# A change to a kernel

A Trainium2 kernel in raw Bass. Each change is traced through the code before it is run; then its result is given, and at the end why.

## The inputs

From the reference program:

~~~python
kernel_name = 'mk_seq_preln_d1_jaxref_r8_4e3b61'
~~~

The reference program's inputs, by name, type and shape:

~~~text
L0_attn_in_seq: float32 [16, 256, 128]
L0_attn_t_k: float32 [128, 128]
L0_attn_t_v: float32 [128, 128]
L0_attn_t_q: float32 [128, 128]
L0_attn_W1: float32 [32, 128]
L0_attn_b1: float32 [32]
L0_attn_W2: float32 [128, 32]
L0_attn_b2: float32 [128]
L0_ffn_attn_norm_w: float32 [128]
L0_ffn_ffn_norm_w: float32 [128]
L0_ffn_qkv_w: float32 [128, 1536]
L0_ffn_qkv_b: float32 [1536]
L0_ffn_proj_w: float32 [1024, 128]
L0_ffn_proj_b: float32 [128]
L0_ffn_attn_sink: float32 [16]
L0_ffn_gate_w: float32 [128, 32]
L0_ffn_gate_b: float32 [32]
L0_ffn_W_up: float32 [32, 128, 256]
L0_ffn_W_down: float32 [32, 128, 128]
~~~

## The kernel

This version passes the check below. Parts that the changes do not touch are left out, as marked.

~~~python
from contextlib import ExitStack
import concourse.bass as bass
import concourse.mybir as mybir
F32 = mybir.dt.float32
BF16 = mybir.dt.bfloat16
I32 = mybir.dt.int32
U32 = mybir.dt.uint32
ALU = mybir.AluOpType
ACT = mybir.ActivationFunctionType
AX = mybir.AxisListType
P = 128
SEQS, TOK, D = 16, 256, 128
TPS = TOK // P
TILES = SEQS * TPS
HID = 32
LR = 0.001
GRAD_SCALE = -LR * 2.0 / (TOK * D)
HEADS, KV, DH = 16, 4, 64
PAIRS = HEADS // 2
HALF = DH // 2
QKV = (HEADS + 2 * KV) * DH
UNITS = 12
CHUNKS = 3 * TPS
EXPERTS, TOPK, DFF = 32, 4, 128
EPS = 1e-5
TINY = 1e-30
INV_SQRT_2PI = 0.3989422804014327
REGION = SEQS * TOK + P
MAX_TILES = 160
GROUP = 4
GROUPS = MAX_TILES // GROUP
TAIL = MAX_TILES - SEQS * TOK * TOPK // P
ROWS = EXPERTS * REGION + TAIL * P
def tiles(ap):
    return ap.rearrange("p (t d) -> p t d", t=TPS)
def hold(eng, sem, value, held):
    eng.wait_ge(sem, value)
    eng.sem_inc(held, 1)
def after(eng, sem, value):
    if not isinstance(value, int) or value > 0:
        eng.wait_ge(sem, value)
def pair_heads(p):
    g2, j = p // 4, p % 4
    return (2 * g2) * 4 + j, (2 * g2 + 1) * 4 + j
def unit(u):
    j, kind = u // 3, u % 3
    if kind < 2:
        p = 2 * j + kind
        return [p], True, slice(2 * p, 2 * p + 2)
    return [2 * j, 2 * j + 1], False, slice(4 * j, 4 * j + 4)
def program(nc, a, out):
    with ExitStack() as ctx:
        def sb(name, shape, dt=F32):
            return ctx.enter_context(nc.sbuf_tensor(name, shape, dt))
        m = {"nc": nc, "a": a, "out": out}
        m["x"] = sb("x_all", [P, TILES, D])
        m["ident"] = sb("ident_sb", [P, P])
# ... lines 58 to 60 left out
        m["before"] = sb("before_bf", [P, P], BF16)
# ... lines 62 to 66 left out
        m["norms"] = sb("norms_sb", [P, 2])
# ... lines 68 to 72 left out
        m["masksum"] = sb("masksum", [P, EXPERTS], BF16)
# ... lines 74 to 76 left out
        m["slots"] = sb("slots_all", [P, TILES, TOPK])
# ... lines 78 to 82 left out
        m["xs"] = nc.dram_tensor("expert_rows", [ROWS, D], F32, kind="Internal").ap()
        m["ys"] = nc.dram_tensor("expert_out", [MAX_TILES * P, D], F32, kind="Internal").ap()
        for n in ("attn_loaded", "moe_loaded", "tail_zeroed"):
            m[n] = ctx.enter_context(nc.semaphore(n))
# ... lines 87 to 91 left out
ATTN_LOADS, MOE_LOADS = 4, 2
def prepare(m):
    nc, a = m["nc"], m["a"]
    with ExitStack() as ctx:
        def sb(name, shape, dt=F32):
            return ctx.enter_context(nc.sbuf_tensor(name, shape, dt))
        def sem(name):
            return ctx.enter_context(nc.semaphore(name))
        NB = QKV + D + EXPERTS
# ... lines 101 to 131 left out
        def _(sp):
            for dst, src in small + [(m["gate"][:], a["gate"])]:
                sp.dma_start(dst, src).then_inc(loaded, 16)
            for dst, src in attn:
                sp.dma_start(dst, src).then_inc(m["attn_loaded"], 16)
            for dst, src in moe:
                sp.dma_start(dst, src).then_inc(m["moe_loaded"], 16)
            sp.wait_ge(filled, 1)
            for j in range(TAIL):
                row = EXPERTS * REGION + j * P
                sp.dma_start(m["xs"][row:row + P, :], m["zeros"][:]).then_inc(m["tail_zeroed"], 16)
            sp.wait_ge(loaded, 16 * (len(small) + 1))
        @block.gpsimd
        def _(pool):
            nc.gpsimd.memset(m["zeros"][:], 0.0).then_inc(filled, 1)
            nc.gpsimd.memset(m["neghalf"][:], -0.5)
            nc.gpsimd.memset(m["ones_bf"][:], 1.0)
            nc.gpsimd.memset(m["masksum"][:], 0.0)
# ... lines 150 to 152 left out
            def step(ins):
                n[0] += 1
                ins.then_inc(step_done, 1)
                v.wait_ge(step_done, n[0])
            v.wait_ge(loaded, 16 * (len(small) + 1))
            V.tensor_copy(m["ident_bf"][:], m["ident"][:])
            V.tensor_copy(m["before"][:], before_f[:])
# ... lines 160 to 170 left out
                step(V.tensor_scalar(pick[:], part[:], m["ident"][0:3, r:r + 1], None, ALU.mult))
                step(V.tensor_tensor(m["bias3"][:], m["bias3"][:], pick[:], ALU.add))
                src, dst = dst, src
def layers(m):
    nc, x, ident = m["nc"], m["x"], m["ident"]
    fast, fast2, b1 = m["fast"], m["fast2"], m["b1"]
    with ExitStack() as ctx:
        def sb(name, shape, dt=F32):
            return ctx.enter_context(nc.sbuf_tensor("l_" + name, shape, dt))
        def ps(name):
            return ctx.enter_context(nc.psum_tensor("l_" + name, [P, 512], F32))
# ... lines 182 to 195 left out
        qT = sb("qT", [P, 2, PAIRS, TOK])
        kpad = sb("kpad", [P, 2, 2, 2, TOK])
        vv = sb("vv", [P, 2, TPS, KV * DH])
        mx, nm, es, sums, rec = (sb(n, [P, 2, 4]) for n in "mx nm es sums rec".split())
        prob, probT = sb("prob", [P, 2, 512]), sb("probT", [P, 2, 512])
        yT = sb("yT", [P, 2, PAIRS, TOK])
        xx, x2, x2sq, h2 = (sb(n, [P, TPS, D]) for n in "xx x2 x2sq h2".split())
        ss, h2T = sb("ss", [P, TPS]), sb("h2T", [P, TOK])
        glog, top, idx = sb("glog", [P, TPS, EXPERTS]), sb("top", [P, TPS, 8]), sb("idx", [P, TPS, 8], U32)
        idxf, ntop, wsum = sb("idxf", [P, TPS, 8]), sb("ntop", [P, TPS]), sb("wsum", [P, TPS])
        wexp, wrec = sb("wexp", [P, TPS, TOPK]), sb("wrec", [P, TPS])
        hot, prod = sb("hot", [P, TPS, TOPK, EXPERTS]), sb("prod", [P, TPS, TOPK, EXPERTS])
        picked, place = sb("picked", [P, TPS, EXPERTS], BF16), sb("place", [P, TPS, EXPERTS])
        slotf, slot = sb("slotf", [P, TPS, TOPK]), sb("slot", [P, TPS * TOPK], U32)
        score = [ps(f"score{i}") for i in range(3)]
        turned = [ps(f"turned{i}") for i in range(2)]
        side_q, side_f, side_g = ps("side_q"), ps("side_f"), ps("side_g")
        names = (
            "ready stat0 rs0 xn xT_ps xT z_ps zT a_ps aT az_ps a_tok z expo gelu tanh slope apdf sloped "
            "rT_ps rT hr_ps h r dh_ps da g_ps w out_ps x1 "
            "stat small norms hn hn_ps hT qkv_ps cos sin added qk_ps qk_out v_out "
            "s_ps mx nm es_in exped den rec normed t_ps probT y_ps yT "
            "proj_ps xx x2 ss rms2 h2 h2_ps h2T gate_ps glog top w_in wexp wrec idx idxf hot picked rank_ps "
            "place prod slotf slot sent x_sum held_v held_p").split()
        s = {n: ctx.enter_context(nc.semaphore("l_" + n)) for n in names}
        block = ctx.enter_context(nc.Block())
        FIRST, LAST = 4, SEQS - 3
        def live(k):
            return not isinstance(k, int) or 0 <= k < SEQS
        def run(eng, iteration):
            for n in range(FIRST):
                iteration(n, n % 2)
            with eng.Fori(0, (LAST + 1 - FIRST) // 2) as j:
                for par in range(2):
                    iteration(j * 2 + (FIRST + par), par)
            for n in range(LAST + 1, SEQS + 4):
                iteration(n, n % 2)
        def tile_of(q, t):
            return bass.ds(q * TPS + t, 1)
        def at_unit(n, par, u):
            A, p = n - 3, (par + 1) % 2
            if u >= UNITS:
                A, p, u = A + 1, 1 - p, u - UNITS
            elif u < 0:
                A, p, u = A - 1, 1 - p, u + UNITS
            return A, p, u, A * UNITS + (u + 1)
        @block.tensor
        def _(pe):
            mm, tr = nc.tensor.matmul, nc.tensor.transpose
            def bias(dst, c0, c1):
                mm(dst, m["ones_bf"][0:3, :], m["bias3"][:, c0:c1], start=True, stop=False)
# ... lines 247 to 268 left out
            def turn_probs(n, par, u):
                A, ap, u, done = at_unit(n, par, u)
                if not live(A):
                    return
                after(pe, s["yT"], done - 2)
                pe.wait_ge(s["normed"], done)
                for k in range(4):
                    ins = tr(turned[u % 2][:, k * P:(k + 1) * P], prob[:, u % 2, k * P:(k + 1) * P], ident[:])
                ins.then_inc(s["t_ps"], 1)
# ... lines 278 to 294 left out
            def x_turn(n, par):
                F = n
                if not live(F):
                    return
                after(pe, s["hT"], n - 1)
                pe.wait_ge(s["xn"], F * TPS + TPS)
                for t in range(TPS):
                    ins = tr(side_f[:, t * P:(t + 1) * P], xn[:, t, :], ident[:])
                ins.then_inc(s["xT_ps"], 1)
            def z_products(n, par):
                F, O = n, n - 1
                if not (live(F) or live(O)):
                    return
                if live(F):
                    pe.wait_ge(s["xT"], F + 1)
                    ins = mm(side_f[:, 0:TOK], m["tkT"][:], xnT[:, par, :], start=True, stop=True)
                else:
                    pe.wait_ge(s["hT"], O)
                if live(O):
                    ins = mm(side_f[:, TOK:], m["tqT"][:], xnT[:, 1 - par, :], start=True, stop=True)
                ins.then_inc(s["z_ps"], 1)
            def a_products(n, par):
                F, O = n, n - 1
                if not (live(F) or live(O)):
                    return
                pe.wait_ge(s["zT"], n + 1)
                after(pe, s["w"], 3 * n)
                if live(F):
                    ins = mm(side_f[0:HID, 0:TOK], fast[:, 0:HID], zT[:, 0, :], start=True, stop=True)
                if live(O):
                    ins = mm(side_f[0:HID, TOK:], fast[:, 0:HID], zT[:, 1, :], start=True, stop=True)
                ins.then_inc(s["a_ps"], 1)
            def z_rows(n, par):
                F = n
                if not live(F):
                    return
                pe.wait_ge(s["aT"], n + 1)
                for t in range(TPS):
                    mm(side_f[:, P + t * P:P + (t + 1) * P], xnT[:, par, t * P:(t + 1) * P], m["tkT"][:],
                       start=True, stop=True)
                for t in range(TPS):
                    ins = tr(side_f[:, t * HID:(t + 1) * HID], aT[:, 0, t * P:(t + 1) * P], ident[0:HID, 0:HID])
                ins.then_inc(s["az_ps"], 1)
            def residual_cols(n, par):
                F = n
                if not live(F):
                    return
                pe.wait_ge(s["a_tok"], F + 1)
                pe.wait_ge(s["z"], F + 1)
                mm(side_f[:, 0:TOK], dkvT[:], xnT[:, par, :], start=True, stop=False)
                pe.wait_ge(s["gelu"], n + 1)
                mm(side_f[:, 0:TOK], fast2[:], hT2[:, 0, :], start=False, stop=True).then_inc(s["rT_ps"], 1)
            def residual_rows(n, par):
                F = n
# ... lines 349 to 359 left out
            def hidden_grad(n, par):
                F = n
                if not live(F):
                    return
                pe.wait_ge(s["h"], F + 1)
                pe.wait_ge(s["r"], F + 1)
                for t in range(TPS):
                    ins = mm(side_f[:, t * HID:(t + 1) * HID], rT[:, t * P:(t + 1) * P], fast[:, HID:],
                             start=True, stop=True)
                ins.then_inc(s["dh_ps"], 1)
            def output(n, par):
                O = n - 1
                if not live(O):
                    return
                after(pe, s["da"], n + 1 if live(n) else 0)
                if not live(n):
                    pe.wait_ge(s["gelu"], n + 1)
                for t in range(TPS):
                    dst, tok = side_f[:, t * P:(t + 1) * P], slice(t * P, (t + 1) * P)
                    mm(dst, xnT[:, 1 - par, tok], m["tqT"][:], start=True, stop=False)
                    ins = mm(dst, hT2[:, 1, tok], fast2[:], start=False, stop=True)
                ins.then_inc(s["out_ps"], 1)
            def gradients(n, par):
                F, B = n, n - 4
                if not live(F):
                    return
                pe.wait_ge(s["da"], F + 1)
                after(pe, s["place"], 3 * (B + 1))
                for t in range(TPS):
                    mm(side_g[:, HID:2 * HID], r[:, t, :], h[:, t, 0:HID], start=(t == 0), stop=(t == TPS - 1))
                for t in range(TPS):
                    mm(side_g[0:HID + 1, P:2 * P], h[:, t, :], r[:, t, :], start=(t == 0), stop=(t == TPS - 1))
                for t in range(TPS):
                    mm(side_g[:, 0:HID], z[:, t, :], da[:, t, :], start=(t == 0), stop=(t == TPS - 1))
                for t in range(TPS):
                    ins = mm(side_g[0:HID, 2 * P:2 * P + 1], da[:, t, :], h[:, t, HID:HID + 1],
                             start=(t == 0), stop=(t == TPS - 1))
                ins.then_inc(s["g_ps"], 1)
            def norm_turn(n, par):
                O = n - 1
                if not live(O):
                    return
                pe.wait_ge(s["x1"], O + 1)
                pe.wait_ge(s["hn"], O * TPS + TPS)
                for t in range(TPS):
                    ins = tr(side_f[:, t * P:(t + 1) * P], hn[:, t, :], ident[:])
                ins.then_inc(s["hn_ps"], 1)
            def qkv(n, par, c):
                N = n - 2
                if not live(N):
                    return
                t, part = c % 2, (2, 0, 1)[c // 2]
                if c == 0:
                    pe.wait_ge(s["hT"], N + 1)
                after(pe, s["qk_out"], N * CHUNKS + c)
                bias(side_q[:], part * 512, (part + 1) * 512)
                mm(side_q[:], hT[:, t * P:(t + 1) * P], m["wqkv"][:, part * 512:(part + 1) * 512],
                   start=False, stop=True).then_inc(s["qkv_ps"], 1)
            def qk_turn(n, par, c):
                N = n - 2
                if not live(N):
                    return
                if c < 2:
                    pe.wait_ge(s["v_out"], N * TPS + c + 1)
                pe.wait_ge(s["added"], N * CHUNKS + c + 1)
                for k in range(2 if c < 2 else 4):
                    ins = tr(side_q[:, k * P:(k + 1) * P], t_cos[:, k * P:(k + 1) * P], ident[:])
                ins.then_inc(s["qk_ps"], 1)
            def project(n, par, t):
                B = n - 4
                cols = slice(t * P, (t + 1) * P)
                bias(side_g[:, cols], QKV, QKV + D)
                for p in range(PAIRS):
                    ins = mm(side_g[:, cols], yT[:, par, p, cols], m["wproj"][:, p, :], start=False,
                             stop=(p == PAIRS - 1))
                ins.then_inc(s["proj_ps"], 1)
            def project_second(n, par):
                B = n - 4
                if not live(B):
                    return
                after(pe, s["w"], 3 * (n if live(n - 1) else 0))
                pe.wait_ge(s["yT"], B * UNITS + UNITS - 1)
                project(n, par, 1)
            def project_first(n, par):
                B = n - 4
                if not live(B):
                    return
                pe.wait_ge(s["yT"], B * UNITS + UNITS)
                project(n, par, 0)
            def h2_turn(n, par):
                B = n - 4
                if not live(B):
                    return
                pe.wait_ge(s["h2"], B * TPS + TPS)
                for t in range(TPS):
                    ins = tr(side_g[:, t * P:(t + 1) * P], h2[:, t, :], ident[:])
                ins.then_inc(s["h2_ps"], 1)
            def gate(n, par):
                B = n - 4
                if not live(B):
                    return
                pe.wait_ge(s["h2T"], B + 1)
                for t in range(TPS):
                    cols = slice(t * EXPERTS, (t + 1) * EXPERTS)
                    bias(side_g[:, cols], QKV + D, QKV + D + EXPERTS)
                    ins = mm(side_g[:, cols], h2T[:, t * P:(t + 1) * P], m["gate"][:], start=False, stop=True)
                ins.then_inc(s["gate_ps"], 1)
            def ranks(n, par):
                B = n - 4
                if not live(B):
                    return
                pe.wait_ge(s["picked"], B * TPS + TPS)
                for t in range(TPS):
                    cols = slice(t * EXPERTS, (t + 1) * EXPERTS)
                    mm(side_g[:, cols], m["ones_bf"][:], m["masksum"][:], start=True, stop=False)
                    if t == 1:
                        mm(side_g[:, cols], m["ones_bf"][:], picked[:, 0, :], start=False, stop=False)
                    ins = mm(side_g[:, cols], m["before"][:], picked[:, t, :], start=False, stop=True)
                ins.then_inc(s["rank_ps"], 1)
# ... lines 479 to 481 left out
            def iteration(n, par):
                for u in range(UNITS):
                    scores(n, par, u + 2)
                    if u % 2 == 0:
                        qkv(n, par, u // 2)
                    values(n, par, u - 1)
                    if u % 2 == 1:
                        qk_turn(n, par, u // 2)
                    for stage in side.get(u, []):
                        stage(n, par)
                    turn_probs(n, par, u)
            pe.wait_ge(s["ready"], 4)
            pe.wait_ge(m["attn_loaded"], ATTN_LOADS * 16)
            run(pe, iteration)
        @block.vector
        def _(v):
            V = nc.vector
            def softmax(n, par, u):
                A, ap, u0, done = at_unit(n, par, u)
                A1, ap1, u1, done1 = at_unit(n, par, u + 1)
                if live(A):
                    cols = unit(u0)[2]
                    b, w = u0 % 2, cols.stop - cols.start
                    v.wait_ge(s["exped"], done)
                    V.tensor_tensor(sums[:, b, 0:w], sums[:, b, 0:w], es[:, b, 0:w], ALU.add).then_inc(s["den"], 1)
                if live(A1):
                    cols1 = unit(u1)[2]
                    b1_, w1 = u1 % 2, cols1.stop - cols1.start
                    sink = m["negsink"][:, cols1]
                    v.wait_ge(s["s_ps"], done1)
                    V.tensor_reduce(mx[:, b1_, 0:w1], score[u1 % 3][:].rearrange("p (h k) -> p h k", h=w1), AX.X,
                                    ALU.max).then_inc(s["mx"], 1)
                if live(A):
                    v.wait_ge(s["den"], done)
                    V.reciprocal(rec[:, b, 0:w], sums[:, b, 0:w]).then_inc(s["rec"], 1)
                if live(A1):
                    v.wait_ge(s["mx"], done1)
                    V.scalar_tensor_tensor(out=nm[:, b1_, 0:w1], in0=mx[:, b1_, 0:w1], scalar=-0.125, in1=sink,
                                           op0=ALU.mult, op1=ALU.min).then_inc(s["nm"], 1)
                if live(A):
                    v.wait_ge(s["rec"], done)
                    k = 512 // w
                    for j in range(w):
                        ins = V.tensor_scalar(prob[:, b, j * k:(j + 1) * k], prob[:, b, j * k:(j + 1) * k],
                                              rec[:, b, j:j + 1], None, ALU.mult)
                    ins.then_inc(s["normed"], 1)
                if live(A1):
                    v.wait_ge(s["nm"], done1)
                    V.tensor_tensor(es[:, b1_, 0:w1], nm[:, b1_, 0:w1], sink, ALU.subtract).then_inc(s["es_in"], 1)
            def x_norm(n, par):
                F = n + 1
                if not live(F):
                    return
                after(v, s["xT_ps"], F)
                for t in range(TPS):
                    V.tensor_scalar(xn[:, t, :], x[:, tile_of(F, t), :].squeeze(1), mv0[:, tile_of(F, t), 0],
                                    rstd0[:, tile_of(F, t)], ALU.subtract, ALU.mult).then_inc(s["xn"], 1)
            def a_bias(n, par):
                F, O = n, n - 1
                if not (live(F) or live(O)):
                    return
                lo, hi = (0 if live(F) else TOK), (512 if live(O) else TOK)
                v.wait_ge(s["a_ps"], n + 1)
                V.tensor_scalar(aT[:].rearrange("p a t -> p (a t)")[:, lo:hi], side_f[0:HID, lo:hi], b1[:], TINY,
                                ALU.add, ALU.add).then_inc(s["aT"], 1)
            def a_rows(n, par):
                F = n
                if not live(F):
                    return
                v.wait_ge(s["az_ps"], F + 1)
                V.tensor_copy(a_tok[:], tiles(side_f[:, 0:TPS * HID])).then_inc(s["a_tok"], 1)
                V.tensor_copy(z[:], tiles(side_f[:, P:P + TOK])).then_inc(s["z"], 1)
                v.wait_ge(s["a_tok"], F + 1)
                V.scalar_tensor_tensor(out=expo[:], in0=a_tok[:], scalar=0.25, in1=a_tok[:],
                                       op0=ALU.mult, op1=ALU.mult).then_inc(s["expo"], 1)
                V.reciprocal(inv[:], a_tok[:]).then_inc(s["slope"], 1)
            def slope_pdf(n, par):
                F = n
# ... lines 560 to 571 left out
            def slope_cdf(n, par):
                F = n
                if not live(F):
                    return
                v.wait_ge(s["hr_ps"], F + 1)
                V.tensor_copy(h[:], tiles(side_f[:, 0:TPS * (HID + 1)])).then_inc(s["h"], 1)
                V.tensor_copy(r[:], tiles(side_f[:, P:P + TOK])).then_inc(s["r"], 1)
                v.wait_ge(s["h"], F + 1)
                V.tensor_tensor(cdf[:], inv[:], h[:, :, 0:HID], ALU.mult).then_inc(s["slope"], 1)
                v.wait_ge(s["apdf"], F + 1)
                v.wait_ge(s["slope"], 6 * F + 6)
                V.tensor_tensor(cdf[:], cdf[:], apdf[:], ALU.add).then_inc(s["sloped"], 1)
            def hidden_grad(n, par):
                F = n
                if not live(F):
                    return
                v.wait_ge(s["sloped"], F + 1)
                v.wait_ge(s["dh_ps"], F + 1)
                V.tensor_tensor(da[:], tiles(side_f[:, 0:TPS * HID]), cdf[:], ALU.mult).then_inc(s["da"], 1)
            def output(n, par):
                O = n - 1
# ... lines 593 to 603 left out
            def normed_rows(n, par):
                O = n - 1
                if not live(O):
                    return
                v.wait_ge(s["norms"], O + 1)
                for t in range(TPS):
                    V.tensor_scalar(hn[:, t, :], x[:, tile_of(O, t), :].squeeze(1), mv[:, t, 0:1], rms[:, t:t + 1],
                                    ALU.subtract, ALU.mult).then_inc(s["hn"], 1)
            def update(n, par):
                F = n - 1
                if not live(F):
                    return
                v.wait_ge(s["g_ps"], F + 1)
                V.scalar_tensor_tensor(out=fast[:], in0=side_g[:, 0:2 * HID], scalar=GRAD_SCALE, in1=fast[:],
                                       op0=ALU.mult, op1=ALU.add).then_inc(s["w"], 1)
                V.scalar_tensor_tensor(out=fast2[:], in0=side_g[0:HID + 1, P:2 * P], scalar=GRAD_SCALE,
                                       in1=fast2[:], op0=ALU.mult, op1=ALU.add).then_inc(s["w"], 1)
                V.scalar_tensor_tensor(out=b1[:], in0=side_g[0:HID, 2 * P:2 * P + 1], scalar=GRAD_SCALE,
                                       in1=b1[:], op0=ALU.mult, op1=ALU.add).then_inc(s["w"], 1)
            def rope(n, par, c):
                N = n - 2
# ... lines 625 to 638 left out
            def attended(n, par):
                B = n - 4
# ... lines 641 to 643 left out
                for t in range(TPS):
                    V.tensor_scalar(xx[:, t, :], x[:, tile_of(B, t), :].squeeze(1), mean_all[:, tile_of(B, t)],
                                    rs_all[:, tile_of(B, t)], ALU.subtract, ALU.mult).then_inc(s["xx"], 1)
                v.wait_ge(s["xx"], TPS * B + TPS)
                v.wait_ge(s["proj_ps"], TPS * B + TPS)
                V.tensor_tensor(x2[:], tiles(side_g[:, 0:TOK]), xx[:], ALU.add).then_inc(s["x2"], 1)
                v.wait_ge(s["x2"], B + 1)
                for t in range(TPS):
                    V.tensor_tensor_reduce(out=x2sq[:, t, :], in0=x2[:, t, :], in1=x2[:, t, :], scale=1.0,
                                           scalar=0.0, op0=ALU.mult, op1=ALU.add,
                                           accum_out=ss[:, t:t + 1]).then_inc(s["ss"], 1)
            def h2_rows(n, par):
                B = n - 4
                if not live(B):
                    return
                after(v, s["sent"], B * (TPS * TOPK * 16))
                v.wait_ge(s["rms2"], 2 * B + 2)
                for t in range(TPS):
                    V.tensor_scalar(h2[:, t, :], x2[:, t, :], ss[:, t:t + 1], None, ALU.mult).then_inc(s["h2"], 1)
            def pick(n, par):
                B = n - 4
                if not live(B):
                    return
                v.wait_ge(s["gate_ps"], B + 1)
                V.tensor_copy(glog[:], side_g[:, 0:TPS * EXPERTS].rearrange("p (t e) -> p t e", t=TPS)) \
                    .then_inc(s["glog"], 1)
                hold(v, s["glog"], B + 1, s["held_v"])
                for t in range(TPS):
                    V.max(top[:, t, :], glog[:, t, :]).then_inc(s["top"], 1)
                v.wait_ge(s["top"], TPS * B + TPS)
                V.tensor_scalar(ntop[:], top[:, :, 0], -1.0, None, ALU.mult).then_inc(s["w_in"], 1)
                for t in range(TPS):
                    V.max_index(idx[:, t, :], top[:, t, :], glog[:, t, :]).then_inc(s["idx"], 1)
            def one_hot(n, par):
                B = n - 4
# ... lines 679 to 683 left out
                for t in range(TPS):
                    V.tensor_tensor(hot[:, t], m["iota_e"][:, None, :].broadcast_to([P, TOPK, EXPERTS]),
                                    idxf[:, t, 0:TOPK][:, :, None].broadcast_to([P, TOPK, EXPERTS]), ALU.is_equal) \
                        .then_inc(s["hot"], 1)
                v.wait_ge(s["hot"], TPS * B + TPS)
                with nc.allow_low_precision("sums of four 0/1 values, exact in bfloat16"):
                    for t in range(TPS):
                        V.tensor_reduce(picked[:, t, :], hot[:, t].rearrange("p k e -> p e k"), AX.X, ALU.add) \
                            .then_inc(s["picked"], 1)
            def places(n, par):
                B = n - 4
                if not live(B):
                    return
                v.wait_ge(s["rank_ps"], B + 1)
                V.tensor_tensor(place[:], side_g[:, 0:TPS * EXPERTS].rearrange("p (t e) -> p t e", t=TPS),
                                m["base_e"][:, None, :].broadcast_to([P, TPS, EXPERTS]), ALU.add) \
                    .then_inc(s["place"], 1)
                for t in range(TPS):
                    v.wait_ge(s["place"], 3 * B + 1 + t)
                    V.tensor_tensor(m["masksum"][:], m["masksum"][:], picked[:, t, :], ALU.add) \
                        .then_inc(s["place"], 1)
                for t in range(TPS):
                    V.tensor_tensor(prod[:, t], hot[:, t], place[:, t, :][:, None, :]
                                    .broadcast_to([P, TOPK, EXPERTS]), ALU.mult).then_inc(s["prod"], 1)
                v.wait_ge(s["prod"], TPS * B + TPS)
                V.tensor_reduce(slotf[:], prod[:], AX.X, ALU.add).then_inc(s["slotf"], 1)
                v.wait_ge(s["slotf"], B + 1)
                V.tensor_copy(m["slots"][:, bass.ds(B * TPS, TPS), :], slotf[:])
                V.tensor_copy(slot[:].rearrange("p (t k) -> p t k", t=TPS), slotf[:]).then_inc(s["slot"], 1)
                v.wait_ge(s["wexp"], TPS * B + TPS)
                V.reciprocal(wrec[:], wsum[:]).then_inc(s["wrec"], 1)
                v.wait_ge(s["wrec"], B + 1)
                V.tensor_tensor(m["weights"][:, bass.ds(B * TPS, TPS), :], wexp[:],
                                wrec[:, :, None].broadcast_to([P, TPS, TOPK]), ALU.mult)
            side = {0: [update], 2: [a_bias], 3: [attended, a_rows], 4: [h2_rows], 5: [slope_pdf],
                    6: [slope_cdf], 7: [hidden_grad, pick], 8: [one_hot], 9: [output], 10: [normed_rows, places],
                    11: [x_norm]}
            def iteration(n, par):
                for u in range(UNITS):
                    softmax(n, par, u)
                    if u % 2 == 0:
                        rope(n, par, u // 2)
                    for stage in side.get(u, []):
                        stage(n, par)
            V.memset(hT2[HID:HID + 1, :, :], 1.0).then_inc(s["ready"], 1)
# ... lines 729 to 738 left out
        def _(act):
            A_ = nc.scalar
# ... lines 741 to 755 left out
            def take_probs(n, par, u):
                A, ap, u, done = at_unit(n, par, u)
                if not live(A):
                    return
                act.wait_ge(s["t_ps"], done)
                after(act, s["y_ps"], done - 2)
                A_.copy(probT[:, u % 2, :], turned[u % 2][:]).then_inc(s["probT"], 1)
            def take_y(n, par, u):
                A, ap, u, done = at_unit(n, par, u)
                if not live(A):
                    return
                pairs, second, _ = unit(u)
                act.wait_ge(s["y_ps"], done)
                if second:
                    A_.copy(yT[:, ap, pairs[0], P:TOK], turned[u % 2][:, 0:P]).then_inc(s["yT"], 1)
                else:
                    A_.copy(yT[:, ap, pairs[0]:pairs[0] + 2, 0:P],
                            turned[u % 2][:, 0:2 * P].rearrange("p (k t) -> p k t", k=2)).then_inc(s["yT"], 1)
            def xT_out(n, par):
                if not live(n):
                    return
                act.wait_ge(s["xT_ps"], n + 1)
                A_.copy(xnT[:, par, :], side_f[:, 0:TOK]).then_inc(s["xT"], 1)
            def zT_out(n, par):
                F, O = n, n - 1
                if not (live(F) or live(O)):
                    return
                lo, hi = (0 if live(F) else 1), (2 if live(O) else 1)
                act.wait_ge(s["z_ps"], n + 1)
                A_.copy(zT[:, lo:hi, :], side_f[:].rearrange("p (a t) -> p a t", a=2)[:, lo:hi, :]) \
                    .then_inc(s["zT"], 1)
            def gelus(n, par):
                F, O = n, n - 1
                if not (live(F) or live(O)):
                    return
                lo, hi = (0 if live(F) else 1), (2 if live(O) else 1)
                act.wait_ge(s["aT"], n + 1)
                A_.activation(hT2[0:HID, lo:hi, :], aT[:, lo:hi, :], ACT.Gelu).then_inc(s["gelu"], 1)
                if live(F):
                    act.wait_ge(s["expo"], F + 1)
                    A_.activation(tanh[:], expo[:], ACT.Tanh).then_inc(s["tanh"], 1)
            def rT_out(n, par):
                if not live(n):
                    return
                act.wait_ge(s["rT_ps"], n + 1)
                A_.copy(rT[:], side_f[:, 0:TOK]).then_inc(s["rT"], 1)
            def hT_out(n, par):
                O = n - 1
                if not live(O):
                    return
                after(act, s["qkv_ps"], O * CHUNKS)
                act.wait_ge(s["hn_ps"], O + 1)
                A_.activation(hT[:], side_f[:, 0:TOK], ACT.Copy, scale=m["norms"][:, 0:1]).then_inc(s["hT"], 1)
            def v_out(n, par, c):
                N = n - 2
                if not live(N):
                    return
                act.wait_ge(s["sin"], 2 * (N * CHUNKS + c) + 2)
                after(act, s["y_ps"], (N - 1) * UNITS)
                A_.copy(vv[:, par, c, :], side_q[:, KV * DH:2 * KV * DH]).then_inc(s["v_out"], 1)
            def qk_out(n, par, c):
                N = n - 2
# ... lines 818 to 831 left out
            def h2T_out(n, par):
                B = n - 4
                if not live(B):
                    return
                act.wait_ge(s["h2_ps"], B + 1)
                A_.activation(h2T[:], side_g[:, 0:TOK], ACT.Copy, scale=m["norms"][:, 1:2]).then_inc(s["h2T"], 1)
            def weights(n, par):
                B = n - 4
                if not live(B):
                    return
                act.wait_ge(s["w_in"], B + 1)
                for t in range(TPS):
                    A_.activation(wexp[:, t, :], top[:, t, 0:TOPK], ACT.Exp, bias=ntop[:, t:t + 1],
                                  accum_out=wsum[:, t:t + 1]).then_inc(s["wexp"], 1)
            side = {0: [xT_out], 1: [zT_out], 4: [gelus], 5: [rT_out, h2T_out], 8: [weights], 11: [hT_out]}
            def iteration(n, par):
                for u in range(UNITS):
                    take_probs(n, par, u - 1)
                    take_y(n, par, u - 2)
                    exps(n, par, u + 1)
                    if u in (0, 2):
                        v_out(n, par, u // 2)
                    if u % 2 == 1:
                        qk_out(n, par, u // 2)
                    for stage in side.get(u, []):
                        stage(n, par)
# ... lines 858 to 860 left out
        def _(pool):
            g = nc.gpsimd
            def rope_add(n, par, c):
                N = n - 2
                if not live(N):
                    return
                w = (4 if c < 2 else 8) * DH
                pool.wait_ge(s["sin"], 2 * (N * CHUNKS + c) + 2)
                g.tensor_tensor(t_cos[:, 0:w], t_cos[:, 0:w], t_sin[:, 0:w], ALU.add).then_inc(s["added"], 1)
            def norms(n, par):
                O = n - 1
# ... lines 872 to 875 left out
                g.tensor_copy(mean_all[:, bass.ds(O * TPS, TPS)], mv[:, :, 0])
                pool.wait_ge(s["small"], O * 6 + 1)
                g.tensor_tensor(rs[:], rs[:], m["neghalf"][:, 0:TPS], ALU.pow).then_inc(s["small"], 1)
                pool.wait_ge(s["small"], O * 6 + 2)
                g.tensor_tensor(sq[:], rs[:], rs[:], ALU.mult).then_inc(s["small"], 1)
                g.tensor_copy(rs_all[:, bass.ds(O * TPS, TPS)], rs[:])
                pool.wait_ge(s["small"], O * 6 + 3)
                g.tensor_tensor(sq[:], sq[:], mv[:, :, 1], ALU.mult).then_inc(s["small"], 1)
                hold(pool, s["small"], O * 6 + 4, s["held_p"])
                g.tensor_scalar(sq[:], sq[:], EPS, None, ALU.add).then_inc(s["small"], 1)
                pool.wait_ge(s["small"], O * 6 + 5)
                g.tensor_tensor(sq[:], sq[:], m["neghalf"][:, 0:TPS], ALU.pow).then_inc(s["small"], 1)
                pool.wait_ge(s["small"], O * 6 + 6)
                g.tensor_tensor(rms[:], sq[:], rs[:], ALU.mult).then_inc(s["norms"], 1)
            def rms2(n, par):
                B = n - 4
                if not live(B):
                    return
                hold(pool, s["ss"], B * 2 + 2, s["held_p"])
                g.tensor_scalar(ss[:], ss[:], 1.0 / D, EPS, ALU.mult, ALU.add).then_inc(s["rms2"], 1)
                pool.wait_ge(s["rms2"], 2 * B + 1)
                g.tensor_tensor(ss[:], ss[:], m["neghalf"][:, 0:TPS], ALU.pow).then_inc(s["rms2"], 1)
                xt = x[:, bass.ds(B * TPS, TPS), :]
                g.tensor_tensor(xt, xt, x2[:], ALU.add).then_inc(s["x_sum"], 1)
            def send(n, par):
                B = n - 4
                if not live(B):
                    return
                pool.wait_ge(s["h2"], TPS * B + TPS)
                hold(pool, s["slot"], B + 1, s["held_p"])
                for t in range(TPS):
                    for k in range(TOPK):
                        g.indirect_dma_start(m["xs"], bass.IndirectOffsetOnAxis(
                            ap=slot[:, t * TOPK + k:t * TOPK + k + 1], axis=0), h2[:, t, :], None) \
                            .then_inc(s["sent"], 16)
            side = {3: [rms2], 9: [norms], 11: [send]}
            def iteration(n, par):
                for u in range(UNITS):
                    if u % 2 == 0:
                        rope_add(n, par, u // 2)
                    for stage in side.get(u, []):
                        stage(n, par)
            g.memset(kpad[:], 0.0).then_inc(s["ready"], 1)
            pool.wait_ge(s["stat0"], 2 * TILES)
            g.tensor_scalar(rstd0[:], mv0[:, :, 1], EPS, None, ALU.add).then_inc(s["rs0"], 1)
            pool.wait_ge(s["rs0"], 1)
            g.tensor_tensor(rstd0[:], rstd0[:], m["neghalf"][:], ALU.pow).then_inc(s["rs0"], 1)
            pool.wait_ge(s["rs0"], 2)
            g.memset(rs[:], 0.0).then_inc(s["ready"], 1)
            run(pool, iteration)
            pool.wait_ge(s["sent"], SEQS * TPS * TOPK * 16)
def experts(m):
    nc, ident = m["nc"], m["ident"]
    with ExitStack() as ctx:
        def sb(name, shape, dt=F32):
            return ctx.enter_context(nc.sbuf_tensor(name, shape, dt))
        def sem(name):
            return ctx.enter_context(nc.semaphore("e_" + name))
# ... lines 934 to 944 left out
        turn, place = sb("turn", [P, 2, TILES, TOPK]), sb("e_place", [P, TILES, TOPK])
# ... lines 946 to 948 left out
        p_xy = [ctx.enter_context(nc.psum_tensor(f"e_xy{b}", [P, 512], F32)) for b in range(2)]
        p_h = [ctx.enter_context(nc.psum_tensor(f"e_h{b}", [P, 512], F32)) for b in range(2)]
        p_up = [ctx.enter_context(nc.psum_tensor(f"e_up{b}", [P, GROUP, 2 * DFF], F32)) for b in range(2)]
# ... lines 952 to 956 left out
        N = GROUPS // 2
        @block.sync
        def _(sp):
# ... lines 960 to 962 left out
            with sp.Fori(0, EXPERTS) as e:
                r = sp.value_load(pad_t[0:1, bass.ds(e, 1)], min_val=0, max_val=ROWS - P)
                sp.dma_start(m["xs"][bass.ds(r, P), :], zeros[:]).then_inc(s["padded"], 16)
            sp.wait_ge(s["padded"], EXPERTS * 16)
            sp.wait_ge(m["tail_zeroed"], TAIL * 16)
            def load(g, b):
                for j in range(GROUP):
                    r = sp.value_load(row_t[0:1, bass.ds(g * GROUP + j, 1)], min_val=0, max_val=ROWS - P)
                    sp.dma_start(xt[:, b, j, :], m["xs"][bass.ds(r, P), :]).then_inc(arrived[b], 16)
            load(0, 0)
            load(1, 1)
# ... lines 974 to 979 left out
        @block.gpsimd
        def _(pool):
            nc.gpsimd.memset(place[:], 0.0)
            nc.gpsimd.memset(upto[:], 1.0).then_inc(s["step"], 1)
            pool.wait_ge(s["step"], 1)
            nc.gpsimd.affine_select(out=upto[:], in_=upto[:], compare_op=ALU.is_ge, fill=0.0, base=0,
                                    pattern=[[1, EXPERTS], [-1, EXPERTS]], channel_multiplier=0).then_inc(s["init"], 1)
            g = nc.gpsimd
            pool.wait_ge(s["planned"], 1)
            for e in range(1, EXPERTS):
                g.tensor_scalar(turn[:, e % 2], m["slots"][:], float(e * REGION), jump[:, e - 1:e], ALU.is_ge,
                                ALU.mult).then_inc(s["place"], 1)
                pool.wait_ge(s["place"], 2 * e - 1)
                g.tensor_tensor(place[:], place[:], turn[:, e % 2], ALU.add).then_inc(s["place"], 1)
                pool.wait_ge(s["place"], 2 * e)
            g.tensor_tensor(m["slots"][:], m["slots"][:], place[:], ALU.add)
        @block.vector
        def _(v):
            V = nc.vector
            n_ = [1]
            def step(ins):
                n_[0] += 1
                ins.then_inc(s["step"], 1)
                v.wait_ge(s["step"], n_[0])
# ... lines 1004 to 1039 left out
        def _(act_):
            A = nc.scalar
            act_.wait_ge(s["planned"], 1)
            act_.sem_inc(s["used"], 2)
            with act_.Fori(0, N) as n:
                for b in range(2):
                    act_.wait_ge(s["xT_ps"], 2 * n + b + 1)
                    A.activation(xT[:, b], p_xy[b][:].rearrange("p (j t) -> p j t", j=GROUP), ACT.Copy,
                                 scale=m["norms"][:, 1:2]).then_inc(s["xT"], 1)
                for b in range(2):
                    act_.wait_ge(s["up_ps"], 2 * n + b + 1)
# ... lines 1051 to 1093 left out
def combine(m):
    nc, x = m["nc"], m["x"]
    BUFS = 4
    with ExitStack() as ctx:
        def sb(name, shape, dt=F32):
            return ctx.enter_context(nc.sbuf_tensor(name, shape, dt))
        def sem(name):
            return ctx.enter_context(nc.semaphore("c_" + name))
# ... lines 1102 to 1108 left out
        @block.gpsimd
        def _(pool):
            pool.wait_ge(ready, 1)
            for t in range(TILES):
                b = t % BUFS
                if t >= BUFS:
                    pool.wait_ge(part, TOPK * (t - BUFS + 1))
                for k in range(TOPK):
                    nc.gpsimd.indirect_dma_start(rows[:, b, k, :], None, m["ys"], bass.IndirectOffsetOnAxis(
                        ap=idx[:, t * TOPK + k:t * TOPK + k + 1], axis=0)).then_inc(gathered[b], 16)
        @block.vector
        def _(v):
            V = nc.vector
            V.tensor_copy(idx[:].rearrange("p (t k) -> p t k", t=TILES), m["slots"][:]).then_inc(ready, 1)
            with v.Fori(0, TILES // BUFS) as n:
                for b in range(BUFS):
                    v.wait_ge(gathered[b], (n + 1) * (TOPK * 16))
                    v.wait_ge(written[b], n * 16 + 16)
                    t = n * BUFS + b
                    for k in range(TOPK):
                        base = x[:, bass.ds(t, 1), :].squeeze(1) if k == 0 else acc[:, b, :]
                        if k:
                            v.wait_ge(part, n * (BUFS * TOPK) + b * TOPK + k)
                        V.scalar_tensor_tensor(out=acc[:, b, :], in0=rows[:, b, k, :],
                                               scalar=m["weights"][:, bass.ds(t, 1), k], in1=base,
                                               op0=ALU.mult, op1=ALU.add).then_inc(part, 1)
        @block.sync
        def _(sp):
            for b in range(BUFS):
                sp.sem_inc(written[b], 16)
            out = m["out"]
            with sp.Fori(0, TILES // BUFS) as n:
                for b in range(BUFS):
                    sp.wait_ge(part, n * (BUFS * TOPK) + (b + 1) * TOPK)
                    sp.dma_start(out[bass.ds((n * BUFS + b) * P, P), :], acc[:, b, :]).then_inc(written[b], 16)
            for b in range(BUFS):
                sp.wait_ge(written[b], (TILES // BUFS + 1) * 16)
# ... lines 1146 to 1149 left out
    split = np.concatenate([np.arange(0, DH, 2), np.arange(1, DH, 2)])
# ... lines 1151 to 1176 left out
def kernel(**inputs):
    import numpy as np
    import concourse.bacc as bacc
    from concourse.bass_utils import run_bass_kernel_spmd
    nc = bacc.Bacc("TRN2", target_bir_lowering=False, num_devices=1)
    arrays = {"in_" + k: np.ascontiguousarray(v) for k, v in _layout(inputs).items()}
    a = {k[3:]: nc.dram_tensor(k, v.shape, mybir.dt.from_np(v.dtype), kind="ExternalInput").ap()
         for k, v in arrays.items()}
    out = nc.dram_tensor("out_x", [SEQS * TOK, D], F32, kind="ExternalOutput").ap()
    program(nc, a, out)
    r = run_bass_kernel_spmd(nc, [arrays], core_ids=[0])
    return r.results[0]["out_x"].reshape(SEQS, TOK, D)
~~~

## The check

Each version is built for the chip and then run in the instruction-level simulator with its race detector on. The run must end, and the outputs must be finite and agree with the reference within bounds. A version can fail by a data race, a semaphore race, a deadlock, NaN or inf, wrong values, a read of memory that it has not written, or a refusal by the build. The simulator fills memory that was never written with NaN and refuses most reads of bytes that still belong to an earlier tile. The race detector takes semaphore waits and drains, with what follows from them, as order. Queue order serves between TensorE's matmuls and transposes, except in the row-tile case below; on another engine it does not order a compute instruction's write after an earlier compute instruction's read, whatever the distance. It also counts as data races, when nothing orders them, two engines on one PSUM bank and 32-partition quadrant, reads included; two matmuls from different row tiles of one tiling mode into one bank and quadrant; and two Pool instructions in which different Q7 cores both read or both write the same 16 partitions, the cores being counted from each operand's start partition. A wait on an engine's compute instruction covers its earlier compute instructions. Most reads of SBUF or PSUM bytes last written under another tensor's name are refused, padding included.

## Change 1, to the kernel above

~~~diff
--- before.py
+++ after.py
@@ -199,7 +199,8 @@
         mx, nm, es, sums, rec = (sb(n, [P, 2, 4]) for n in "mx nm es sums rec".split())
         prob, probT = sb("prob", [P, 2, 512]), sb("probT", [P, 2, 512])
         yT = sb("yT", [P, 2, PAIRS, TOK])
-        xx, x2, x2sq, h2 = (sb(n, [P, TPS, D]) for n in "xx x2 x2sq h2".split())
+        xx, x2, x2sq = (sb(n, [P, TPS, D]) for n in "xx x2 x2sq".split())
+        h2 = sb("h2", [P, 2, TPS, D])
         ss, h2T = sb("ss", [P, TPS]), sb("h2T", [P, TOK])
         glog, top, idx = sb("glog", [P, TPS, EXPERTS]), sb("top", [P, TPS, 8]), sb("idx", [P, TPS, 8], U32)
         idxf, ntop, wsum = sb("idxf", [P, TPS, 8]), sb("ntop", [P, TPS]), sb("wsum", [P, TPS])
@@ -216,10 +217,10 @@
             "stat small norms hn hn_ps hT qkv_ps cos sin added qk_ps qk_out v_out "
             "s_ps mx nm es_in exped den rec normed t_ps probT y_ps yT "
             "proj_ps xx x2 ss rms2 h2 h2_ps h2T gate_ps glog top w_in wexp wrec idx idxf hot picked rank_ps "
-            "place prod slotf slot sent x_sum held_v held_p").split()
+            "place prod masksum slotf slot sent x_sum held_v held_p").split()
         s = {n: ctx.enter_context(nc.semaphore("l_" + n)) for n in names}
         block = ctx.enter_context(nc.Block())
-        FIRST, LAST = 4, SEQS - 3
+        FIRST, LAST = 6, SEQS - 3
         def live(k):
             return not isinstance(k, int) or 0 <= k < SEQS
         def run(eng, iteration):
@@ -228,7 +229,7 @@
             with eng.Fori(0, (LAST + 1 - FIRST) // 2) as j:
                 for par in range(2):
                     iteration(j * 2 + (FIRST + par), par)
-            for n in range(LAST + 1, SEQS + 4):
+            for n in range(LAST + 1, SEQS + 5):
                 iteration(n, n % 2)
         def tile_of(q, t):
             return bass.ds(q * TPS + t, 1)
@@ -384,7 +385,7 @@
                 if not live(F):
                     return
                 pe.wait_ge(s["da"], F + 1)
-                after(pe, s["place"], 3 * (B + 1))
+                after(pe, s["place"], B + 1)
                 for t in range(TPS):
                     mm(side_g[:, HID:2 * HID], r[:, t, :], h[:, t, 0:HID], start=(t == 0), stop=(t == TPS - 1))
                 for t in range(TPS):
@@ -452,7 +453,7 @@
                     return
                 pe.wait_ge(s["h2"], B * TPS + TPS)
                 for t in range(TPS):
-                    ins = tr(side_g[:, t * P:(t + 1) * P], h2[:, t, :], ident[:])
+                    ins = tr(side_g[:, t * P:(t + 1) * P], h2[:, par, t, :], ident[:])
                 ins.then_inc(s["h2_ps"], 1)
             def gate(n, par):
                 B = n - 4
@@ -498,7 +499,7 @@
             V = nc.vector
             def softmax(n, par, u):
                 A, ap, u0, done = at_unit(n, par, u)
-                A1, ap1, u1, done1 = at_unit(n, par, u + 1)
+                A1, ap1, u1, done1 = at_unit(n, par, u + 2)
                 if live(A):
                     cols = unit(u0)[2]
                     b, w = u0 % 2, cols.stop - cols.start
@@ -656,10 +657,10 @@
                 B = n - 4
                 if not live(B):
                     return
-                after(v, s["sent"], B * (TPS * TOPK * 16))
+                after(v, s["sent"], (B - 1) * (TPS * TOPK * 16))
                 v.wait_ge(s["rms2"], 2 * B + 2)
                 for t in range(TPS):
-                    V.tensor_scalar(h2[:, t, :], x2[:, t, :], ss[:, t:t + 1], None, ALU.mult).then_inc(s["h2"], 1)
+                    V.tensor_scalar(h2[:, par, t, :], x2[:, t, :], ss[:, t:t + 1], None, ALU.mult).then_inc(s["h2"], 1)
             def pick(n, par):
                 B = n - 4
                 if not live(B):
@@ -698,26 +699,24 @@
                 V.tensor_tensor(place[:], side_g[:, 0:TPS * EXPERTS].rearrange("p (t e) -> p t e", t=TPS),
                                 m["base_e"][:, None, :].broadcast_to([P, TPS, EXPERTS]), ALU.add) \
                     .then_inc(s["place"], 1)
-                for t in range(TPS):
-                    v.wait_ge(s["place"], 3 * B + 1 + t)
-                    V.tensor_tensor(m["masksum"][:], m["masksum"][:], picked[:, t, :], ALU.add) \
-                        .then_inc(s["place"], 1)
-                for t in range(TPS):
-                    V.tensor_tensor(prod[:, t], hot[:, t], place[:, t, :][:, None, :]
-                                    .broadcast_to([P, TOPK, EXPERTS]), ALU.mult).then_inc(s["prod"], 1)
-                v.wait_ge(s["prod"], TPS * B + TPS)
-                V.tensor_reduce(slotf[:], prod[:], AX.X, ALU.add).then_inc(s["slotf"], 1)
-                v.wait_ge(s["slotf"], B + 1)
-                V.tensor_copy(m["slots"][:, bass.ds(B * TPS, TPS), :], slotf[:])
-                V.tensor_copy(slot[:].rearrange("p (t k) -> p t k", t=TPS), slotf[:]).then_inc(s["slot"], 1)
                 v.wait_ge(s["wexp"], TPS * B + TPS)
                 V.reciprocal(wrec[:], wsum[:]).then_inc(s["wrec"], 1)
+            def slots(n, par):
+                B = n - 4
+                if not live(B):
+                    return
+                v.wait_ge(s["prod"], B + 1)
+                V.tensor_reduce(slotf[:], prod[:], AX.X, ALU.add).then_inc(s["slotf"], 1)
                 v.wait_ge(s["wrec"], B + 1)
                 V.tensor_tensor(m["weights"][:, bass.ds(B * TPS, TPS), :], wexp[:],
                                 wrec[:, :, None].broadcast_to([P, TPS, TOPK]), ALU.mult)
+                v.wait_ge(s["slotf"], B + 1)
+                after(v, s["sent"], B * (TPS * TOPK * 16))
+                V.tensor_copy(slot[:].rearrange("p (t k) -> p t k", t=TPS), slotf[:]).then_inc(s["slot"], 1)
+                V.tensor_copy(m["slots"][:, bass.ds(B * TPS, TPS), :], slotf[:])
             side = {0: [update], 2: [a_bias], 3: [attended, a_rows], 4: [h2_rows], 5: [slope_pdf],
                     6: [slope_cdf], 7: [hidden_grad, pick], 8: [one_hot], 9: [output], 10: [normed_rows, places],
-                    11: [x_norm]}
+                    11: [x_norm, slots]}
             def iteration(n, par):
                 for u in range(UNITS):
                     softmax(n, par, u)
@@ -897,22 +896,35 @@
                 g.tensor_tensor(ss[:], ss[:], m["neghalf"][:, 0:TPS], ALU.pow).then_inc(s["rms2"], 1)
                 xt = x[:, bass.ds(B * TPS, TPS), :]
                 g.tensor_tensor(xt, xt, x2[:], ALU.add).then_inc(s["x_sum"], 1)
-            def send(n, par):
-                B = n - 4
-                if not live(B):
-                    return
-                pool.wait_ge(s["h2"], TPS * B + TPS)
-                hold(pool, s["slot"], B + 1, s["held_p"])
-                for t in range(TPS):
-                    for k in range(TOPK):
-                        g.indirect_dma_start(m["xs"], bass.IndirectOffsetOnAxis(
-                            ap=slot[:, t * TOPK + k:t * TOPK + k + 1], axis=0), h2[:, t, :], None) \
-                            .then_inc(s["sent"], 16)
-            side = {3: [rms2], 9: [norms], 11: [send]}
+            def spread(n, par):
+                B = n - 4
+                if not live(B):
+                    return
+                pool.wait_ge(s["place"], B + 1)
+                g.tensor_tensor(prod[:], hot[:], place[:, :, None, :].broadcast_to([P, TPS, TOPK, EXPERTS]),
+                                ALU.mult).then_inc(s["prod"], 1)
+                for t in range(TPS):
+                    after(pool, s["masksum"], TPS * B + t)
+                    g.tensor_tensor(m["masksum"][:], m["masksum"][:], picked[:, t, :], ALU.add) \
+                        .then_inc(s["masksum"], 1)
+            def send(n, par, i):
+                B = n - 5
+                if not live(B):
+                    return
+                if i == 0:
+                    pool.wait_ge(s["h2"], TPS * B + TPS)
+                    hold(pool, s["slot"], B + 1, s["held_p"])
+                for c in range(2 * i, 2 * i + 2):
+                    t, k = c // TOPK, c % TOPK
+                    g.indirect_dma_start(m["xs"], bass.IndirectOffsetOnAxis(
+                        ap=slot[:, c:c + 1], axis=0), h2[:, 1 - par, t, :], None).then_inc(s["sent"], 16)
+            side = {3: [rms2], 9: [norms], 10: [spread]}
             def iteration(n, par):
                 for u in range(UNITS):
                     if u % 2 == 0:
                         rope_add(n, par, u // 2)
+                    if u < TPS * TOPK // 2:
+                        send(n, par, u)
                     for stage in side.get(u, []):
                         stage(n, par)
             g.memset(kpad[:], 0.0).then_inc(s["ready"], 1)
~~~

### Trace

**Step 1. Hunks in diff order.**
- SBUF: `h2` becomes `[P, 2, TPS, D]`, 2048 bytes per partition instead of 1024.
- Semaphores: `masksum` is added.
- `FIRST` goes from 4 to 6. The tail of `run` extends from n = 19 to n = 20.
- PE `gradients` waits for `place` at B+1 instead of 3(B+1).
- PE `h2_turn` reads `h2[:, par, t, :]`.
- Vector `softmax` looks ahead to unit u+2. It touches `mx`, `nm`, `es` and the `score` banks.
- Vector `h2_rows` writes `h2[:, par]` and waits for `sent` at (B-1)·128.
- Vector `places` loses the masksum adds, the prod multiplies and the slot work. New `slots` runs at u = 11.
- Pool gains `spread` at u = 10 (prod and masksum). `send` moves to B = n-5, two DMAs at each of u = 0..3.

**Step 2. Trip counts.** The loop runs (14-6)//2 = 4 times, n = 6..13, with par 0 on even n. The tail is n = 14..20. At n = 6, send has B = 1; at n = 13, `x_norm` has F = 14. Both are live, so the unconditional `live` inside the loop is right. `send` is live for n = 5..20, that is B = 0..15. At n = 20 the other printed stages have F = 19 to 21, O = 19, N = 18, A = 16 to 18 and B = 16, and all of them return. The guards of `attended` and `one_hot` are left out.

**Step 3. Softmax start.** Could units 0 or 1 of sequence 0 be skipped? At n = 2, u = 10, `at_unit(…, 12)` gives A = 0, unit 0, done 1; at u = 11 it gives unit 1, done 2. At n = 3, u = 0 it gives unit 2. None is skipped or repeated, and the largest u is 13, so one subtraction suffices.

**Step 4. Softmax halves.** Now u1 % 2 equals u0 % 2, so b1_ = b. Does unit u+2 overwrite something unit u still needs?
- `es[b]`: the add for unit u reads it. The new write comes after `v.wait_ge(s["den"], done)`.
- `mx[b]`: its last reader was the nm instruction of unit u, followed by a wait on `nm` two steps earlier.
- `nm[b]`: its ACT readers belong to unit u's exps. `v.wait_ge(s["exped"], done)` comes first, and the den add already relies on that wait for all of unit u's exponentials. The body of `exps` is left out.
- `sums[b]`: `reciprocal` is issued before the nm of unit u+2, so an ACT wait on nm or es_in covers it.

**Step 5. prob.** nm(u+2) is now issued before the normalising of prob for unit u. Could exps(u+2) overwrite `prob[:, b]` too early? At ACT step u+1, `take_probs(n, par, u)` comes before `exps(…, u+2)` and waits for `t_ps` at unit u's count. PE sets that after waiting for `normed`. The write therefore follows both the multiply and the transposes.

**Step 6. Score banks and progress.** Vector step u now needs scores(u+2), which PE issues first in its step u. PE must have finished step u-1, whose last wait is normed(u-1), from Vector step u-1. qk_turn at PE step 2c+1 needs rope from Vector step 2c and the Pool add. Those come earlier. A PE side stage at step u may depend on Vector's side stages of step u but not of u+1. The PE side table is left out. The natural positions (z_rows after u = 2, norm_turn and gradients at 10 or later) close no cycle. Exps(u+1) needs nm from Vector step u-1, earlier than before. The tensor_reduce reads bank (u+2)%3, and ACT reads that bank only after nm(u+2), so no bank is shared at that time.

**Step 7. `place` count.** It now gets one increment per B. The gradients wait B+1 means Vector has read side_g for B. For n < 4 it is skipped, at n = 4 it is 1, at n = 15 it is 12. No printed wait still uses the old multiple.

**Step 8. spread: prod.** Pool waits for place B+1, and hot, picked and place were written earlier on Vector. The operands are SBUF with three free dimensions [2,4,32], place having step 0 in the middle. This matches the 3-D tensor_tensor patterns the Trainium skill describes in its page on DVE scalar operands. All start at partition 0, so each Q7 core keeps its own partitions. `slots` waits for prod B+1 before Vector can rewrite hot or place. Pool's next prod write waits for place B+2, issued after Vector finished reading prod. The prod wait fell from 2B+2 to B+1, matching one increment.

**Step 9. spread: masksum and picked.** PE `ranks` for B+1 waits only for `picked`, yet masksum is now written by Pool. What orders them? Also, Vector's next picked write must follow Pool's read of picked, and the prod wait does not cover the adds issued after prod. In iteration n+1, Vector `h2_rows` at u = 4 waits for `rms2` at 2(B+1)+2, which comes from Pool instructions issued after both adds. A wait on a compute instruction covers its engine's earlier compute instructions. `one_hot` at u = 8 follows, so picked(B+1) carries that order to PE as well. In the other direction, Pool writes masksum(B) after place, which follows rank_ps, so PE's reads are over. The adds wait for 2B and then 2B+1 between themselves. At B = 0 the first wait is skipped and masksum holds the memset from `prepare`. The bf16 counts per partition stay at 32 or below, exact.

**Step 10. send and h2.** B's rows are written at n = B+4 in half par. Send runs at n = B+5 and reads `1 - par`, the same half. `h2_rows` for B reuses B-2's half and waits for (B-1)·128. Could DMAs of B-1, already issued at u = 0..3, supply those counts instead? Sends of B-1 wait for slot B, which Vector sets only after `after(v, s["sent"], B * …)` in slots(B-1), value (B-1)·128. Everything up to B-2 has thus landed before a DMA of B-1 starts, and no foreign increment can meet the wait.

**Step 11. slot.** slots(B) waits for B·128 before overwriting slot, so B-1's offset reads are complete. Sends of B need slot B+1, so exactly B·128 can have been issued. Pool's c = 0..7 gives t = c//4 and k = c%4, columns as before. The final wait of 16·128 matches 128 DMAs of 16.

**Step 12. Cycle through Pool.** Pool at n, u = 0 waits for Vector's slots of n-1. That needs prod (Pool n-1, u = 10) and the earlier sends (Pool n-1, u = 0..3), all previously issued. The rms2 at u = 3 comes after the last send pair, and Vector needs it at u = 4. No loop forms.

**Step 13. Moved weights work.** wrec is awaited. ACT rewrites wexp only after the next w_in, later on Vector. slotf's last read, the copy to `m["slots"]`, has no increment, but the following iteration's Vector wait on its own xx covers it before slotf is rewritten. The `slots` tensor is read after this block.

**Step 14. Weighing.** The riskiest new access is Pool's masksum add against PE's next rank matmuls and Vector's next picked write. `v.wait_ge(s["rms2"], 2 * B + 2)` in `h2_rows` closes it. The prob reuse closes through `t_ps`. What remains open is the hidden PE side table under the deeper lookahead and any hidden wait on `place` or `prod`. The forecast is a pass.

Verdict before the run: it passes the check (chance of passing: 82 in 100).

### Result

The version passed the check.

## Why change 1 passed

A near version failed with a data race:

~~~text
RaceCondition: Single-core race (core 0)
WRITE(l_slot) without proper synchronization with prior op READ(l_slot) that updates l_sent to 16, but this WRITE only waited on l_sent >= 0.
Prior Instruction I-8656 :  PL DMACopy out=[dt.float32@expert_rows_set:[[128, 139264], [1, 128]]] in=[dt.float32@l_h2_set:[[512, 128], [1, 128]], dt.uint32@l_slot_set:[[8, 128], [1, 1]], R[Pool_last_index_8654]] queue=qPoolDynamic mode=Copy oob_is_err=True cce_op=AluOpType.bypass single_packet=False ant_dge_precooked=False  update:S[l_sent]+=16
[cut]
~~~

From that version to this one:

~~~diff
--- before.py
+++ after.py
@@ -712,4 +712,5 @@
                                 wrec[:, :, None].broadcast_to([P, TPS, TOPK]), ALU.mult)
                 v.wait_ge(s["slotf"], B + 1)
+                after(v, s["sent"], B * (TPS * TOPK * 16))
                 V.tensor_copy(slot[:].rearrange("p (t k) -> p t k", t=TPS), slotf[:]).then_inc(s["slot"], 1)
                 V.tensor_copy(m["slots"][:, bass.ds(B * TPS, TPS), :], slotf[:])
~~~

`slot` is where it could most easily have broken. `send` now runs one iteration late (`B = n - 5`), so its eight DMAs for B-1 are issued at u = 0..3 of the iteration where `slots` rewrites the single-buffered `slot` for B at u = 11. Each DMA reads its offsets from `slot`, and its issue is not its completion.

The line that keeps this right is `after(v, s["sent"], B * (TPS * TOPK * 16))`. Sends of B wait for slot B+1, so exactly 128·B increments can exist there, and the full count means B-1 has landed.

The near version lacks only that line. Its remaining wait on `sent`, in `h2_rows`, is `(B - 1) * …`, one sequence short for `slot`. At B = 1 it is 0 and is skipped. That matches "WRITE(l_slot)" against a DMA reading `l_slot_set` that "only waited on l_sent >= 0"; the pair is likely slots(1) against a send of sequence 0.

The deciding rule is in the message and in the Trainium skill's DMA page: only the full completion count shows that a DMA is done. In the kernel before the change, `h2_rows` waited for `B * (TPS * TOPK * 16)` ahead of the slot write and protected it.

On a chip. No chip run of this version is shown, and a pass in the simulator leaves that open.

The trace in hindsight. The forecast was right. Step 11 decided it: `slots` for B waits for 128·B before rewriting `slot`, and the near version shows the race that appears without that wait. Step 10 rightly showed that the lower count in `h2_rows` fits a two-half `h2` and cannot be met by foreign increments. Recounted: four loop trips over n = 6..13, 128 DMAs of 16 giving 2048, and masksum waits of 2B and 2B+1.



Step 14 ranked the masksum add as riskiest, while the near version broke at `slot`. Steps 4 and 6 rested on left-out lines (`exps`, `scores`, the PE side table). The result settles those doubts for the check: no deadlock and no bank conflict appeared with the lookahead of two units. Step 8 applied a Vector page's pattern shapes to Pool; the build accepted the operand.

To carry over. When a DMA issue is moved to a later iteration and its data buffer is doubled so that the wait can be relaxed, check every other buffer the DMA reads, such as its offset tile. One left single must still be rewritten only after the DMA is done with it, as `slot` is here through its own wait for the full count.
